# A change to a kernel

A Trainium2 kernel in raw Bass. Each change is traced through the code before it is run; then its result is given, and at the end why.

## The inputs

From the reference program:

~~~python
kernel_name = 'mk_gnn_resnorm_d4_gnn_r32_69cb88'
~~~

The reference program's inputs, by name, type and shape:

~~~text
x: float32 [3125, 128]
src: int32 [103125]
dst: int32 [103125]
edge_weight: float32 [103125]
L0_gnn_weight: float32 [128, 128]
L0_gnn_b: float32 [128]
L1_gnn_W: float32 [128, 128]
L1_gnn_att_src: float32 [4, 32]
L1_gnn_att_dst: float32 [4, 32]
L1_gnn_gat_bias: float32 [128]
L1_gnn_skip_W: float32 [128, 128]
L1_gnn_skip_b: float32 [128]
L1_gnn_ln_g: float32 [128]
L1_gnn_ln_b: float32 [128]
L2_gnn_Wq: float32 [128, 128]
L2_gnn_Wk: float32 [128, 128]
L2_gnn_Wv: float32 [128, 128]
L2_gnn_Wo: float32 [128, 128]
L3_gnn_w1_l: float32 [128, 256]
L3_gnn_w1_r: float32 [128, 256]
L3_gnn_b1: float32 [256]
L3_gnn_w2_l: float32 [256, 128]
L3_gnn_w2_r: float32 [256, 128]
L3_gnn_b2: float32 [128]
~~~

## The kernel

This version passes the check below. Parts that the changes do not touch are left out, as marked.

~~~python
from contextlib import ExitStack
import concourse.bass as bass
from concourse import mybir
F32 = mybir.dt.float32
BF16 = mybir.dt.bfloat16
I32 = mybir.dt.int32
I16 = mybir.dt.int16
ALU = mybir.AluOpType
ACT = mybir.ActivationFunctionType
AX_X = mybir.AxisListType.X
P = 128
N = 3125
D = 128
E = 103125
NT = -(-N // P)
NP = NT * P
REST = N - (NT - 1) * P
BANK = 512
CW = 400
NCW = NP // CW
HALF = NP // 2
HB = NCW // 2
UN = 5
HEADS = 4
PAIR = 64
C = D // HEADS
NCH = -(-E // P)
ECT = -(-NCH // P)
# ... lines 29 to 31 left out
WD = 3
# ... lines 33 to 35 left out
LW = 8
LAPS = 4 * (NP // (4 * WD * LW))
ROWS = LAPS * LW * WD
WT = -(-(LAPS * LW + 1) // P)
# ... lines 40 to 42 left out
RING = 2
# ... lines 44 to 46 left out
ROUNDING = 1.5 * 2 ** 23
BIG = 1.0e30
# ... lines 49 to 54 stand in the diff
        self.x = ins["x"]
        self.src = ins["src"]
        self.dst = ins["dst"]
# ... lines 58 to 63 left out
        self.L1_gnn_gat_bias = ins["L1_gnn_gat_bias"]
        self.L1_gnn_skip_W = ins["L1_gnn_skip_W"]
        self.L1_gnn_skip_b = ins["L1_gnn_skip_b"]
        self.L1_gnn_ln_g = ins["L1_gnn_ln_g"]
        self.L1_gnn_ln_b = ins["L1_gnn_ln_b"]
        self.L2_gnn_Wq = ins["L2_gnn_Wq"]
        self.L2_gnn_Wk = ins["L2_gnn_Wk"]
# ... lines 71 to 78 left out
class NormBuffers:
    def __init__(self, sb, layer):
        self.s6 = sb(f"{layer}_ln_s6", [P, NT, 6])
        self.mean = sb(f"{layer}_ln_mean", [P, NT])
        self.dif = sb(f"{layer}_ln_dif", [P, NT])
        self.var = sb(f"{layer}_ln_var", [P, NT])
        self.root = sb(f"{layer}_ln_root", [P, NT])
def edge_tables(nc, k):
    with ExitStack() as ctx:
        def sb(name, shape, dt=F32):
            return ctx.enter_context(nc.sbuf_tensor(name, shape, dt))
        def sem(name):
            return ctx.enter_context(nc.semaphore(name))
# ... lines 92 to 95 left out
        pair = sb("pair", [P, ECT, P, 2])
# ... lines 97 to 117 left out
        own = sb("own", [P, WT, 2 * P])
# ... lines 119 to 125 left out
        end = sb("end", [P, WT])
        crowd = sb("crowd", [P, WT])
        first = sb("first", [P, WT])
        more = sb("more", [P, WT])
        past = sb("past", [P, WT])
        before = sb("before", [P, WT])
        nought = sb("nought", [P, 2 * (NP - ROWS) * NP // P])
        ps = ctx.enter_context(nc.psum_tensor("ps_tab", [P, 8, BANK], F32))
# ... lines 134 to 141 left out
        block = ctx.enter_context(nc.Block())
# ... lines 143 to 219 left out
            def step(ins):
                count[0] += 1
                ins.then_inc(dve_done, 1)
                dve.wait_ge(dve_done, count[0])
# ... lines 224 to 367 left out
        def sb(name, shape, dt=F32):
            return ctx.enter_context(nc.sbuf_tensor(name, shape, dt))
        def sem(name):
            return ctx.enter_context(nc.semaphore(name))
# ... lines 372 to 375 left out
        ps = ctx.enter_context(nc.psum_tensor("bm_ps", [P, 8, BANK], F32))
        used, lows, made, copied, redo_step, redo_made, redo_used, redo_copied, redo_stored = map(
            sem, ("bm_used", "bm_lows", "bm_made", "bm_copied", "bm_redo_step", "bm_redo_made", "bm_redo_used",
                  "bm_redo_copied", "bm_redo_stored"))
        stored = [[sem(f"bm_stored{s}{h}") for h in range(2)] for s in range(2)]
        block = ctx.enter_context(nc.Block())
# ... lines 382 to 517 left out
def tile_columns(t, width=D, per_bank=4):
    return t // per_bank, (t % per_bank) * width
def flat(ps, columns=NP):
    return ps[:, :, :].rearrange("p b c -> p (b c)")[:, 0:columns]
def tiles_of(ps):
    return flat(ps).rearrange("p (t d) -> p t d", d=D)
def project(pe, ps, left, weights):
    for t in range(NT):
        b, c = tile_columns(t)
        for n, (lt, w) in enumerate(zip(left, weights)):
            last = pe.matmul(ps[:, b, c:c + D], lt[:, t * P:(t + 1) * P], w, start=n == 0, stop=True,
                             skip_group_check=n > 0)
    return last
def turn(pe, ps, nodes, ident):
    for t in range(NT):
        b, c = tile_columns(t)
        last = pe.transpose(ps[:, b, c:c + P], nodes[:, t, :], ident)
    return last
# ... lines 536 to 538 left out
        last = pe.transpose(ps[:, b, c:c + P], feats[:, t * P:(t + 1) * P], ident)
# ... lines 540 to 543 left out
class Chain:
    def __init__(self, eng, sem):
        self.eng, self.sem, self.n = eng, sem, 0
    def step(self, ins):
        self.n += 1
        ins.then_inc(self.sem, 1)
        self.eng.wait_ge(self.sem, self.n)
def normalise(dve, ch, b, src, dst, var_ready, root_ready, n):
    for t in range(NT):
        last = dve.bn_stats(b.s6[:, t, :], src[:, t, :])
# ... lines 554 to 565 left out
    wide = [P, SPLIT, D]
    src, dst = src[:, 0:SPLIT], dst[:, 0:SPLIT]
# ... lines 568 to 570 left out
def normalise_rest(act, b, src, dst, var_ready, root_ready, n):
    act.wait_ge(var_ready, 2 * n - 1)
    act.activation(b.root[:], b.var[:], ACT.Sqrt).then_inc(root_ready, 1)
    act.wait_ge(var_ready, 2 * n)
    for t in range(SPLIT, NT):
        last = act.activation(dst[:, t], src[:, t], ACT.Identity, scale=b.root[:, t:t + 1], bias=b.mean[:, t:t + 1])
    last.then_inc(root_ready, 1)
def load_rows(sp, tile, matrix, t):
    return sp.dma_start(tile.rearrange("p (t h l) -> p t h l", t=1, l=SL), matrix[:, bass.ds(t, 1)])
# ... lines 580 to 590 left out
def mean_over_edges(nc, k, name, nodes, out_t, inv_deg, load_inv):
    with ExitStack() as ctx:
        def sem(what):
            return ctx.enter_context(nc.semaphore(f"{name}_{what}"))
        ring = ctx.enter_context(nc.sbuf_tensor(f"{name}_ring", [P, UN, NP], F32))
        left = ctx.enter_context(nc.sbuf_tensor(f"{name}_left", [P, UN, D], F32))
        counts = ctx.enter_context(nc.sbuf_tensor(f"{name}_counts", [P, UN, NP], BF16))
        parts = ctx.enter_context(nc.sbuf_tensor(f"{name}_parts", [P, UN, PARTS, D], BF16))
        ps = ctx.enter_context(nc.psum_tensor(f"{name}_ps", [P, 8, BANK], F32))
        loaded = [sem(f"loaded{u}") for u in range(UN)]
# ... lines 601 to 604 left out
        block = ctx.enter_context(nc.Block())
# ... lines 606 to 612 left out
        def _(sp):
            load_tiles(sp, k.count_sr, ring, used, loaded)
            if load_inv:
                sp.dma_start(inv_deg[:], k.inv_deg_d.partition_broadcast(P)).then_inc(inv_in, 16)
        @block.gpsimd
        def _(pool):
            with pool.Fori(0, NT // UN) as lap:
                for u in range(UN):
# ... lines 621 to 624 left out
                    own = ring[:, u, bass.ds(t * P, P)]
# ... lines 626 to 650 left out
        def _(dve):
            def few():
                with dve.Fori(0, NT // UN) as lap:
                    for u in range(UN):
# ... lines 655 to 664 left out
                        dve.tensor_copy(counts[:, u, :], ring[:, u, :]).then_inc(rounded, 1)
# ... lines 666 to 668 left out
            dve.wait_ge(used, UN + NT)
            if load_inv:
# ... lines 671 to 677 stand in the diff
        def sem(name):
            return ctx.enter_context(nc.semaphore(name))
        TWO = 2
        WIDE = TWO * P
        SUPERS = -(-NT // TWO)
        LAST = SUPERS - 1
# ... lines 684 to 690 left out
        GROUPS = ((0, 12), (12, 20), (20, 25))
        PLACES = (((0, 0, 3), (1, 3, 3), (2, 6, 3), (7, 9, 3)), ((0, 12, 3), (1, 15, 3), (2, 18, 2)),
# ... lines 693 to 699 stand in the diff
        count_t = sb("gr_count_t", [P, NT, WIDE])
        r = sb("gr_r", [P, TWO, NP])
        wide_watt = sb("gr_wide_watt", [P, HEADS, P])
        e_flat = e[:].rearrange("p t c -> p (t c)")
        XT = e_flat[:, 0:NP]
        HT = e_flat[:, NP:2 * NP]
        agg = r[:, 0, :]
        T = r[:, 1, :].rearrange("p (t d) -> p t d", d=D)
        left = e_flat[:, 0:UN * D].rearrange("p (u d) -> p u d", d=D)
# ... lines 709 to 716 left out
        eps = sb("gr_eps", [P, 1])
        norm = NormBuffers(sb, "gcn")
# ... lines 719 to 724 left out
        node = sb("gr_node", [P, TWO, TWO * (C + 1)])
        ps = ctx.enter_context(nc.psum_tensor("gr_ps", [P, 8, BANK], F32))
        spread, rows_made, rows_kept = map(sem, ("gr_spread", "gr_rows_made", "gr_rows_kept"))
        gcn_in = [sem(f"gr_gcn_in{u}") for u in range(UN)]
        (weights_in, gcn_left, gcn_used, sums_by_act, sums_by_dve, layered, rectified, turned_h, normed, var_ready,
         root_ready, x_ready, x_turned, xt_out, headed, heads_out, watt_step, padded) = map(
            sem, ("gr_weights_in", "gr_gcn_left", "gr_gcn_used", "gr_sums_by_act", "gr_sums_by_dve", "gr_layered",
                  "gr_rectified", "gr_turned_h", "gr_normed", "gr_var", "gr_root", "gr_x_ready", "gr_x_turned",
                  "gr_xt_out", "gr_headed", "gr_heads_out", "gr_watt_step", "gr_padded"))
        loaded = [sem(f"gr_loaded{j}") for j in range(TWO)]
        (set_up, looped, masked, bests, small, ranged, turned, raised, weighed, summed, drained, joined, kept, turned_n,
         taken_n, stored, held, opened, levelled,
         held_sp) = map(
            sem, ("gr_set_up", "gr_looped", "gr_masked", "gr_bests", "gr_small", "gr_ranged", "gr_turned", "gr_raised",
# ... lines 739 to 744 stand in the diff
        def need(eng, what, value):
            if not isinstance(value, int) or value > 0:
                eng.wait_ge(what, value)
        def is_super(g, which):
            return isinstance(g, int) and g == which
        def width(g):
            return 1 if is_super(g, LAST) else TWO
# ... lines 752 to 763 left out
        def counts_done(g):
            return g * 5 + (2 * width(g) + 1)
        @block.sync
        def _(sp):
# ... lines 768 to 780 stand in the diff
                    for j in range(width(g + 1)):
                        load(g + 1, j)
# ... lines 783 to 790 stand in the diff
            for s, a in ((0, k.L1_gnn_att_src), (1, k.L1_gnn_att_dst)):
                sp.dma_start(att[:, s].rearrange("p h c -> p (h c)"), a.rearrange("h c -> (h c)").partition_broadcast(P)
                             ).then_inc(weights_in, 16)
            with sp.Fori(0, NT // UN) as lap:
# ... lines 795 to 807 stand in the diff
            pool.memset(eps[:], EPS_LN).then_inc(set_up, 1)
            pool.memset(heads[:], 1.0).then_inc(set_up, 1)
            with pool.Fori(0, NT // UN) as lap:
                for u in range(UN):
                    t = lap * UN + u
                    pool.wait_ge(gcn_used, t + 1)
                    pool.tensor_copy(left[:, u, :].unsqueeze(1), k.X[:, bass.ds(t, 1), :]).then_inc(gcn_left, 1)
            def super_tile(g):
                for j in range(width(g)):
                    pool.wait_ge(loaded[j], g * 16 + 16)
                    own = count[:, j, bass.ds((g * TWO + j) * P, P)]
# ... lines 819 to 828 left out
        def _(pe):
# ... lines 830 to 850 left out
            def turn_x(n):
                pe.wait_ge(x_ready, n + 1)
                for t in range(*GROUPS[n]):
                    b, c = tile_columns(t)
                    last = pe.transpose(ps[:, b, c:c + P], k.X[:, t, :], k.ident[:])
                last.then_inc(x_turned, 1)
# ... lines 857 to 997 left out
        def _(act):
# ... lines 999 to 1009 left out
            def take_counts(g, part):
# ... lines 1011 to 1016 left out
                for j in range(w if part < 2 else 1):
                    act.wait_ge(turned_n, g * 5 + (part * w + j + 1))
# ... lines 1019 to 1022 left out
                    else:
                        act.activation(count_t[:, 2 * CUT, 0:w * P], ps[:, 0, 0:w * P], ACT.Copy).then_inc(taken_n, 1)
            def drain(g, h):
                act.wait_ge(summed, g * HEADS + (h + 1))
                act.activation(out_t[:], ps[:, 7, 0:P], ACT.Copy).then_inc(drained, 1)
# ... lines 1028 to 1035 stand in the diff
                    before = h > 0 or not is_super(g, 0)
                    for i in range(PIECES):
                        power(g, h, i)
# ... lines 1039 to 1058 left out
            def deviate(n):
                tiles = slice(*GROUPS[n])
                act.wait_ge(var_ready, n + 1)
                act.activation(norm.root[:, tiles], norm.var[:, tiles], ACT.Sqrt, scale=1.0 / D, bias=eps[:]
                               ).then_inc(root_ready, 1)
            def take_x(n):
                first, end = GROUPS[n]
                act.wait_ge(x_turned, n + 1)
                act.activation(XT[:, first * P:end * P], flat(ps)[:, first * P:end * P], ACT.Copy).then_inc(xt_out, 1)
            def take_heads(n):
                act.wait_ge(headed, n + 1)
                for b, first, tiles in PLACES[n]:
                    own = slice(first, first + tiles)
# ... lines 1072 to 1111 left out
        def _(dve):
# ... lines 1113 to 1212 left out
            steps = Chain(dve, normed)
# ... lines 1214 to 1239 left out
            best(0, 1, 0)
            best(0, 1, 1)
# ... lines 1242 to 1345 stand in the diff
        def sem(name):
            return ctx.enter_context(nc.semaphore(name))
        RING = 4
        PIECES = ((4, 0, 4), (5, 4, 4), (6, 8, 4), (4, 12, 4), (5, 16, 4), (6, 20, 4), (4, 24, 1))
# ... lines 1350 to 1372 stand in the diff
                step(t, t % RING, t // RING)
        def exists(t, by):
# ... lines 1375 to 1401 stand in the diff
                halves = 1 if (first + n) * P <= HALF else 2
                pe.wait_ge(weighed, t * 2 + (2 * RING + halves))
# ... lines 1404 to 1407 left out
                last.then_inc(turned, 1)
# ... lines 1409 to 1418 left out
            def step(t, u, lap):
# ... lines 1420 to 1427 left out
                if exists(t, 2):
                    score(t + 2, u + 2, 0)
# ... lines 1430 to 1447 stand in the diff
                    half = p[:, u % 2, s * HALF:(s + 1) * HALF]
                    act.activation(half, half, ACT.Exp, scale=-1.0, bias=low[:, u % 2]).then_inc(raised, 1)
            def take(t, i):
                bank, first, n = PIECES[i]
                act.wait_ge(turned, t * NPIECE + (2 * NPIECE + i + 1))
                act.activation(pt[:, i, 0:n * P], ps[:, bank, 0:n * P], ACT.Copy).then_inc(taken, 1)
            def step(t, u, lap):
                for i in range(3):
                    take(t, i)
                if exists(t, 2):
                    mask(t + 2, (u + 2) % RING, lap + (u + 2) // RING)
                if exists(t, 1):
# ... lines 1460 to 1467 stand in the diff
        def _(dve):
# ... lines 1469 to 1474 stand in the diff
                if s == 0:
                    hold(dve, turned, t * NPIECE + NPIECE, held)
                dve.tensor_tensor_reduce(
                    out=p[:, u % 2, s * HALF:(s + 1) * HALF].rearrange("p (b c) -> p b c", c=CW), in0=ps[:, 0:HB, 0:CW],
                    in1=closed[:, u % 2, s * HALF:(s + 1) * HALF].rearrange("p (b c) -> p b c", c=CW),
                    scale=1.0, scalar=3.0e38, op0=ALU.add, op1=ALU.min, accum_out=low_u[:, u % 2, s:s + 1]
                    ).then_inc(bounds, 1)
            def bound(t, u):
                dve.wait_ge(bounds, t * 2 + 4)
                dve.tensor_tensor(low[:, u % 2], low_u[:, u % 2, 0:1], low_u[:, u % 2, 1:2], ALU.min
                                  ).then_inc(bounded, 1)
# ... lines 1486 to 1492 stand in the diff
                dve.wait_ge(weighed, t * 2 + (2 * RING + 2))
                dve.tensor_copy(z[:, bass.ds(t, 1), :], z_u[:, u % 2].unsqueeze(1))
# ... lines 1495 to 1501 stand in the diff
                    bound(t + 1, u + 1)
                    weigh(t + 1, u + 1, 0)
                    weigh(t + 1, u + 1, 1)
                if exists(t, 2):
                    lowest(t + 2, u + 2, 0)
# ... lines 1507 to 1512 stand in the diff
            bound(0, 0)
            weigh(0, 0, 0)
# ... lines 1515 to 1518 left out
            dve.wait_ge(kept, NT + 1)
def finish_attention(nc, k, acc_t, z, deg):
    with ExitStack() as ctx:
        def sb(name, shape, dt=F32):
            return ctx.enter_context(nc.sbuf_tensor(name, shape, dt))
        def sem(name):
            return ctx.enter_context(nc.semaphore(name))
# ... lines 1526 to 1529 left out
        inv = sb("fa_inv", [P, NT])
# ... lines 1531 to 1533 left out
        T = sb("fa_t", [P, NT, D])
        b = NormBuffers(sb, "att")
        ps = ctx.enter_context(nc.psum_tensor("fa_ps", [P, 8, BANK], F32))
        loaded, joined, copied, projected, chain, var_ready, root_ready, x_ready, x_turned = map(
# ... lines 1538 to 1541 left out
        block = ctx.enter_context(nc.Block())
        @block.sync
        def _(sp):
            sp.dma_start(wv[:], k.L2_gnn_Wv).then_inc(loaded, 16)
            sp.dma_start(wo[:], k.L2_gnn_Wo).then_inc(loaded, 16)
            sp.wait_ge(deg_copied, 1)
            sp.dma_start(k.inv_deg_d.rearrange("(t p) -> t p", p=P), inv_t[:]).then_inc(stored, 16)
            sp.wait_ge(stored, 16)
# ... lines 1550 to 1563 left out
        def _(act):
            for n, joint in enumerate((wv_t, wvo)):
                act.wait_ge(joined, n + 1)
                act.activation(joint[:], ps[:, n, 0:D], ACT.Copy).then_inc(copied, 1)
            normalise_rest(act, b, T, k.X, var_ready, root_ready, 1)
            act.wait_ge(x_turned, 1)
            act.activation(k.XT[:, 0:NP], flat(ps), ACT.Copy)
        @block.vector
        def _(dve):
            ch = Chain(dve, chain)
# ... lines 1574 to 1592 left out
        def sb(name, shape, dt=F32):
            return ctx.enter_context(nc.sbuf_tensor(name, shape, dt))
        def sem(name):
            return ctx.enter_context(nc.semaphore(name))
# ... lines 1597 to 1603 left out
        ps = ctx.enter_context(nc.psum_tensor("sh_ps", [P, 8, BANK], F32))
        loaded, made, hid, y_made, y_out, own_made = map(
            sem, ("sh_loaded", "sh_made", "sh_hid", "sh_y_made", "sh_y_out", "sh_own_made"))
        block = ctx.enter_context(nc.Block())
# ... lines 1608 to 1637 left out
        def _(dve):
            dve.wait_ge(y_made, 1)
            dve.tensor_copy(Y[:], tiles_of(ps)).then_inc(y_out, 1)
# ... lines 1641 to 1649 left out
def finish_sage(nc, k, agg, own_t):
    with ExitStack() as ctx:
        def sb(name, shape, dt=F32):
            return ctx.enter_context(nc.sbuf_tensor(name, shape, dt))
        def sem(name):
            return ctx.enter_context(nc.semaphore(name))
        T = sb("fs_t", [P, NT, D])
        b = NormBuffers(sb, "sage")
        ps = ctx.enter_context(nc.psum_tensor("fs_ps", [P, 8, BANK], F32))
        chain, z_ready, gated, turned, var_ready, root_ready, x_ready, stored = map(
            sem, ("fs_chain", "fs_z", "fs_gated", "fs_turned", "fs_var", "fs_root", "fs_x", "fs_stored"))
        block = ctx.enter_context(nc.Block())
        @block.vector
        def _(dve):
            ch = Chain(dve, chain)
            dve.tensor_tensor(agg[:], agg[:], own_t[:], ALU.add).then_inc(z_ready, 1)
            dve.wait_ge(turned, 1)
            ch.step(dve.tensor_tensor(T[:], tiles_of(ps), k.X[:], ALU.add))
            normalise(dve, ch, b, T[:], T[:], var_ready, root_ready, 1)
            dve.sem_inc(x_ready, 1)
        @block.scalar
        def _(act):
            act.wait_ge(z_ready, 1)
            act.activation(agg[:], agg[:], ACT.Sigmoid).then_inc(gated, 1)
            normalise_rest(act, b, T, T, var_ready, root_ready, 1)
        @block.tensor
        def _(pe):
            pe.wait_ge(gated, 1)
            turn_back(pe, ps, agg, k.ident[:]).then_inc(turned, 1)
        @block.sync
        def _(sp):
            sp.wait_ge(x_ready, 1)
            sp.dma_start(k.out[0:(NT - 1) * P, :].rearrange("(t p) d -> p t d", p=P), T[:, 0:NT - 1, :]
                         ).then_inc(stored, 16)
            sp.dma_start(k.out[(NT - 1) * P:N, :], T[0:REST, NT - 1, :]).then_inc(stored, 16)
            sp.wait_ge(stored, 32)
def clear_semaphores(nc):
    free = nc.free_semaphores
    assert len(free) == max(free) - min(free) + 1
    with nc.Block() as block:
        @block.gpsimd
        def _(pool):
            pool.sem_clear(range(min(free), max(free) + 1))
def program(nc, ins, out):
    k = Kernel(ins, out)
    def dram(name, shape, dt=F32):
        return nc.dram_tensor(name, shape, dt, kind="Internal").ap()
    k.pairs_d = dram("edge_pairs", (2 * NCH * P,))
    adj = dram("adjacency", (2 * NP * NP,))
    k.adj_w = adj[0:2 * ROWS * NP].rearrange("(w p c) -> p w c", p=KEYS, c=2 * SL)
    k.adj_rest = adj[2 * ROWS * NP:2 * NP * NP].rearrange("(p c) -> p c", p=P)
    by_part = adj.rearrange("(t p h v l) -> v p t h l", p=P, h=HI, v=2, l=SL)
# ... lines 1702 to 1708 stand in the diff
            return ctx.enter_context(nc.sbuf_tensor(name, shape, dt))
        k.X = sb("X", [P, NT, D])
        k.ident = sb("ident", [P, P])
        k.zeros = sb("zeros", [P, CW], BF16)
        with ExitStack() as edges:
            def esb(name, shape, dt=F32):
                return edges.enter_context(nc.sbuf_tensor(name, shape, dt))
            k.chunk_in = [ctx.enter_context(nc.semaphore(f"chunk_in{b}")) for b in range(BATCHES)]
            k.own_in = [ctx.enter_context(nc.semaphore(f"own_in{b}")) for b in range(BATCHES)]
# ... lines 1718 to 1725 left out
            k.low_grid = esb("low_grid", [P, SL, 2], I16)
            edge_tables(nc, k)
# ... lines 1728 to 1748 stand in the diff
            finish_sage(nc, k, agg, own_t)
_INS = ["x", "src", "dst", "edge_weight", "L0_gnn_weight", "L0_gnn_b", "L1_gnn_W", "L1_gnn_att_src",
        "L1_gnn_att_dst", "L1_gnn_gat_bias", "L1_gnn_skip_W", "L1_gnn_skip_b", "L1_gnn_ln_g", "L1_gnn_ln_b",
# ... lines 1752 to 1768 left out
~~~

## The check

Each version is built for the chip and then run in the instruction-level simulator with its race detector on. The run must end, and the outputs must be finite and agree with the reference within bounds. A version can fail by a data race, a semaphore race, a deadlock, NaN or inf, wrong values, a read of memory that it has not written, or a refusal by the build. The simulator fills memory that was never written with NaN and refuses most reads of bytes that still belong to an earlier tile.

## Change 1, to the kernel above

~~~diff
--- before.py
+++ after.py
@@ -49,6 +49,7 @@
 EXACT = 256
 EPS_LN = 1e-5
 SPLIT = 14
+FULL_NODES = (NT - 1) * (C + 1)
 class Kernel:
     def __init__(self, ins, out):
         self.out = out
@@ -671,7 +672,7 @@
                 dve.wait_ge(inv_in, 16)
             dve.tensor_tensor(out_t[:].rearrange("p (b c) -> p b c", c=CW), ps[:, :, 0:CW],
                               inv_deg[:].rearrange("p (b c) -> p b c", c=CW), ALU.mult)
-def gcn_gat_rows(nc, k, heads, cols, e):
+def gcn_gat_rows(nc, k, heads, cols, e, count):
     with ExitStack() as ctx:
         def sb(name, shape, dt=F32):
             return ctx.enter_context(nc.sbuf_tensor(name, shape, dt))
@@ -693,7 +694,6 @@
                   ((4, 20, 3), (5, 23, 2)))
         PER_BANK = BANK // P
         TURNS = NT // PER_BANK + 1
-        count = sb("gr_count", [P, TWO, NP])
         closed = sb("gr_closed", [P, TWO, NP], BF16)
         big = sb("gr_big", [P, 1])
         src_rows = sb("gr_src_rows", [P, HEADS, NP])
@@ -739,6 +739,7 @@
                   "gr_weighed", "gr_summed", "gr_drained", "gr_joined", "gr_kept", "gr_turned_n", "gr_taken_n",
                   "gr_stored", "gr_held", "gr_opened", "gr_levelled", "gr_held_sp"))
         node_stored = [sem(f"gr_node_stored{i}") for i in range(TWO)]
+        nodes_in, next_in = sem("gr_nodes_in"), sem("gr_next_in")
         block = ctx.enter_context(nc.Block())
         counts_out = k.count_sr.rearrange("(b p) c -> p b c", p=P)
         both = k.ident[0:ROWS, :].rearrange("p (q c) -> p q c", c=PAIR)[:, :, 0:C + 1]
@@ -768,13 +769,18 @@
             def load(g, j):
                 load_rows(sp, count[:, j, :], k.count_rs, g * TWO + j).then_inc(loaded[j], 16)
             def store_node(g, h):
-                n = width(g) * (C + 1)
+                n = TWO * (C + 1)
                 hold(sp, kept, g * HEADS + (h + 1), held_sp)
                 sp.dma_start(k.node_d[:, h, bass.ds(g * (TWO * (C + 1)), n)], node[:, h % TWO, 0:n]
                              ).then_inc(node_stored[h % TWO], 16)
             def super_tile(g):
                 if not is_super(g, 0):
                     store_node(g - 1, HEADS - 1)
+                if is_super(g, LAST):
+                    for i in range(TWO):
+                        sp.wait_ge(node_stored[i], LAST * TWO * 16)
+                    sp.dma_start(count[:, 1, 0:HEADS * FULL_NODES].rearrange("p (h c) -> p h c", h=HEADS), k.node_d
+                                 ).then_inc(nodes_in, 16)
                 hold(sp, turned_n, counts_done(g), held_sp)
                 hold(sp, masked, g * TWO + width(g), held_sp)
                 if not is_super(g, LAST):
@@ -783,8 +789,9 @@
                 hold(sp, taken_n, counts_done(g), held_sp)
                 w = width(g) * P
                 sp.dma_start(counts_out[:, :, bass.ds(g * WIDE, w)], count_t[:, :, 0:w]).then_inc(stored, 16)
-                for h in range(HEADS - 1):
-                    store_node(g, h)
+                if not is_super(g, LAST):
+                    for h in range(HEADS - 1):
+                        store_node(g, h)
             sp.dma_start(gcn_w[:], k.L0_gnn_weight).then_inc(weights_in, 16)
             sp.dma_start(gcn_bias[:], k.L0_gnn_b.rearrange("(p a) -> p a", a=1)).then_inc(weights_in, 16)
             sp.dma_start(mixing[:, 0:D], k.L1_gnn_W).then_inc(weights_in, 16)
@@ -795,13 +802,16 @@
                 for u in range(UN):
                     sp.wait_ge(gcn_used, lap * UN + (u + 1))
                     load_rows(sp, ring[u], k.weight_rs, lap * UN + u).then_inc(gcn_in[u], 16)
+            sp.dma_start(k.skip_w[:], k.L1_gnn_skip_W).then_inc(next_in, 16)
+            for n, v in enumerate((k.L1_gnn_gat_bias, k.L1_gnn_skip_b, k.L1_gnn_ln_g, k.L1_gnn_ln_b)):
+                sp.dma_start(k.vecs[:, n], v.partition_broadcast(P)).then_inc(next_in, 16)
+            for n, v in enumerate((k.L2_gnn_Wq, k.L2_gnn_Wk)):
+                sp.dma_start(k.wqk[:, n], v).then_inc(next_in, 16)
             load(0, 0)
             load(0, 1)
             each_super(sp, super_tile)
-            store_node(LAST, HEADS - 1)
             sp.wait_ge(stored, SUPERS * 16)
-            for i in range(TWO):
-                sp.wait_ge(node_stored[i], SUPERS * TWO * 16)
+            sp.wait_ge(nodes_in, 16)
         @block.gpsimd
         def _(pool):
             pool.memset(big[:], BIG).then_inc(set_up, 1)
@@ -1028,8 +1038,12 @@
             def keep(g, h):
                 w = width(g)
                 act.wait_ge(joined, g * HEADS + (h + 1))
-                need(act, node_stored[h % TWO], (g * TWO + h // TWO) * 16)
-                act.activation(node[:, h % TWO, 0:w * (C + 1)], ps[:, 6, 0:w * (C + 1)], ACT.Copy).then_inc(kept, 1)
+                if is_super(g, LAST):
+                    place = k.last_node[:, h, :]
+                else:
+                    need(act, node_stored[h % TWO], (g * TWO + h // TWO) * 16)
+                    place = node[:, h % TWO, :]
+                act.activation(place, ps[:, 6, 0:w * (C + 1)], ACT.Copy).then_inc(kept, 1)
             def super_tile(g):
                 for h in range(HEADS):
                     g0, h0 = (g, h - 1) if h else (g - 1, HEADS - 1)
@@ -1242,104 +1256,12 @@
             level(0, 0)
             each_super(dve, super_tile)
             weigh_rest(LAST, HEADS - 1)
-def finish_gat(nc, k):
-    with ExitStack() as ctx:
-        def sb(name, shape, dt=F32):
-            return ctx.enter_context(nc.sbuf_tensor(name, shape, dt))
-        def sem(name):
-            return ctx.enter_context(nc.semaphore(name))
-        XT = sb("fg_xt", [P, NP])
-        node = sb("fg_node", [P, HEADS, NT, C + 1])
-        inv = sb("fg_inv", [P, HEADS * NT])
-        T = sb("fg_t", [P, NT, D])
-        x_b = sb("fg_x_b", [P, NT, D])
-        w = sb("fg_w", [D, D])
-        vecs = sb("fg_vecs", [P, 4, D])
-        b = NormBuffers(sb, "gat")
-        ps = ctx.enter_context(nc.psum_tensor("fg_ps", [P, 8, BANK], F32))
-        loaded, turned, copied, projected, chain, var_ready, root_ready = map(
-            sem, ("fg_loaded", "fg_turned", "fg_copied", "fg_projected", "fg_chain", "fg_var", "fg_root"))
-        block = ctx.enter_context(nc.Block())
-        @block.sync
-        def _(sp):
-            sp.dma_start(node[:].rearrange("p h t c -> p h (t c)"), k.node_d).then_inc(loaded, 16)
-            sp.dma_start(w[:], k.L1_gnn_skip_W).then_inc(loaded, 16)
-            for n, v in enumerate((k.L1_gnn_gat_bias, k.L1_gnn_skip_b, k.L1_gnn_ln_g, k.L1_gnn_ln_b)):
-                sp.dma_start(vecs[:, n], v.partition_broadcast(P)).then_inc(loaded, 16)
-        @block.tensor
-        def _(pe):
-            turn(pe, ps, k.X, k.ident[:]).then_inc(turned, 1)
-            pe.wait_ge(copied, 1)
-            pe.wait_ge(loaded, 96)
-            project(pe, ps, [XT], [w[:]]).then_inc(projected, 1)
-        @block.scalar
-        def _(act):
-            act.wait_ge(turned, 1)
-            act.activation(XT[:], flat(ps), ACT.Copy).then_inc(copied, 1)
-            normalise_rest(act, b, T, T, var_ready, root_ready, 1)
-            normalise_rest(act, b, T, k.X, var_ready, root_ready, 2)
-        @block.vector
-        def _(dve):
-            ch = Chain(dve, chain)
-            wide = [P, NT, D]
-            dve.wait_ge(loaded, 96)
-            ch.step(dve.tensor_tensor(vecs[:, 0], vecs[:, 0], vecs[:, 1], ALU.add))
-            ch.step(dve.tensor_tensor(x_b[:], k.X[:], vecs[:, 3].unsqueeze(1).to_broadcast(wide), ALU.add))
-            by_head = node[:].rearrange("p h t c -> p (h t) c")
-            ch.step(dve.tensor_scalar(inv[:], by_head[:, :, C], 1e-16, None, ALU.add))
-            ch.step(dve.reciprocal(inv[:], inv[:]))
-            for h in range(HEADS):
-                ch.step(dve.tensor_tensor(T[:, :, h * C:(h + 1) * C], node[:, h, :, 0:C],
-                                          inv[:, h * NT:(h + 1) * NT].unsqueeze(2).to_broadcast([P, NT, C]), ALU.mult))
-            ch.step(dve.tensor_tensor(T[:], T[:], vecs[:, 0].unsqueeze(1).to_broadcast(wide), ALU.add))
-            dve.wait_ge(projected, 1)
-            ch.step(dve.tensor_tensor(T[:], T[:], tiles_of(ps), ALU.add))
-            normalise(dve, ch, b, T[:], T[:], var_ready, root_ready, 1)
-            ch.step(dve.tensor_tensor(T[:], T[:], vecs[:, 2].unsqueeze(1).to_broadcast(wide), ALU.mult))
-            ch.step(dve.tensor_tensor(T[:], T[:], x_b[:], ALU.add))
-            normalise(dve, ch, b, T[:], k.X[:], var_ready, root_ready, 2)
-def attention_project(nc, k, QN, KT):
-    with ExitStack() as ctx:
-        wq = ctx.enter_context(nc.sbuf_tensor("ap_wq", [D, D], F32))
-        wk = ctx.enter_context(nc.sbuf_tensor("ap_wk", [D, D], F32))
-        ps = ctx.enter_context(nc.psum_tensor("ap_ps", [P, 8, BANK], F32))
-        loaded = ctx.enter_context(nc.semaphore("ap_loaded"))
-        turned = ctx.enter_context(nc.semaphore("ap_turned"))
-        flipped = ctx.enter_context(nc.semaphore("ap_flipped"))
-        made = ctx.enter_context(nc.semaphore("ap_made"))
-        copied = ctx.enter_context(nc.semaphore("ap_copied"))
-        block = ctx.enter_context(nc.Block())
-        @block.sync
-        def _(sp):
-            sp.dma_start(wq[:], k.L2_gnn_Wq).then_inc(loaded, 16)
-            sp.dma_start(wk[:], k.L2_gnn_Wk).then_inc(loaded, 16)
-        @block.tensor
-        def _(pe):
-            turn(pe, ps, k.X, k.ident[:]).then_inc(turned, 1)
-            pe.wait_ge(flipped, 2)
-            pe.wait_ge(loaded, 32)
-            for n, w in enumerate((wq, wk)):
-                for b in range(NCW):
-                    if n:
-                        pe.wait_ge(copied, b + 1)
-                    pe.matmul(ps[:, b, 0:CW], w[:], k.XT[:, b * CW:(b + 1) * CW], start=True, stop=True
-                              ).then_inc(made, 1)
-        @block.scalar
-        def _(act):
-            act.wait_ge(turned, 1)
-            act.activation(k.XT[:, 0:4 * BANK], flat(ps)[:, 0:4 * BANK], ACT.Copy).then_inc(flipped, 1)
-            for b in range(NCW):
-                act.wait_ge(made, b + 1)
-                act.activation(QN[:, b * CW:(b + 1) * CW], ps[:, b, 0:CW], ACT.Copy, scale=-float(D) ** -0.5
-                               ).then_inc(copied, 1)
-        @block.vector
-        def _(dve):
-            dve.wait_ge(turned, 1)
-            dve.tensor_copy(k.XT[:, 4 * BANK:NP], flat(ps)[:, 4 * BANK:NP]).then_inc(flipped, 1)
-            for b in range(NCW):
-                dve.wait_ge(made, NCW + b + 1)
-                dve.tensor_copy(KT[:, b * CW:(b + 1) * CW], ps[:, b, 0:CW])
-def attend_rows(nc, k, QN, KT, acc_t, z, deg):
+            dve.wait_ge(next_in, 7 * 16)
+            dve.wait_ge(turned_n, counts_done(LAST))
+            dve.wait_ge(masked, LAST * TWO + 1)
+            dve.tensor_tensor(count[:, 0].rearrange("p (t d) -> p t d", d=D), k.X[:],
+                              k.vecs[:, 3].unsqueeze(1).to_broadcast([P, NT, D]), ALU.add)
+def attend_rows(nc, k, acc_t, z, deg, pair):
     with ExitStack() as ctx:
         def sb(name, shape, dt=F32):
             return ctx.enter_context(nc.sbuf_tensor(name, shape, dt))
@@ -1350,23 +1272,42 @@
         NPIECE = len(PIECES)
         FREE_AT = (0, 0, 0, 1, 2, 3, 4)
         LAPS = NT // RING - 1
-        counts = sb("ar_counts", [P, RING, NP])
+        GROUPS = ((0, 12), (12, 20), (20, 25))
+        CHUNKS = ((0, 1, 2), (3, 4, 5), (6, 7))
+        CHUNK_BANK = (0, 1, 2, 3, 4, 7, 5, 6)
+        QN = sb("ar_qn", [P, NP])
+        more = sb("ar_counts", [P, RING - 2, NP])
+        counts = [more[:, 0], more[:, 1], pair[:, 0], pair[:, 1]]
         left = sb("ar_left", [P, RING, P])
         closed = sb("ar_closed", [P, 2, NP], BF16)
         big = sb("ar_big", [P, 1])
+        eps = sb("ar_eps", [P, 1])
+        spare = sb("ar_spare", [P, 1])
         p = sb("ar_p", [P, 2, NP])
         low_u = sb("ar_low_u", [P, 2, 2])
         low = sb("ar_low", [P, 2, 1])
         z_u = sb("ar_z_u", [P, 2, 2])
         pt = sb("ar_pt", [P, NPIECE, BANK])
+        wqk_t = sb("ar_wqk_t", [D, 2, D])
+        joint = sb("ar_joint", [D, D])
+        inv = sb("ar_inv", [P, HEADS, NT])
+        norm = NormBuffers(sb, "gat")
+        T = p[:, 0].rearrange("p (t d) -> p t d", d=D)
+        x_b = pair[:, 0].rearrange("p (t d) -> p t d", d=D)
+        node = pair[:, 1, 0:HEADS * FULL_NODES].rearrange("p (h t c) -> p h t c", h=HEADS, c=C + 1)
         ps = ctx.enter_context(nc.psum_tensor("ar_ps", [P, 8, BANK], F32))
         loaded = [sem(f"ar_loaded{u}") for u in range(RING)]
         (big_set, left_ready, masked, scored, bounds, bounded, raised, weighed, turned, taken, summed, kept,
          held) = map(sem, ("ar_big_set", "ar_left_ready", "ar_masked", "ar_scored", "ar_bounds", "ar_bounded",
                            "ar_raised", "ar_weighed", "ar_turned", "ar_taken", "ar_summed", "ar_kept", "ar_held"))
+        (w_turned, w_out, joined, joint_out, old_turned, old_out, projected, chain, nodes_used, x_b_used, var_ready,
+         root_ready, mean_ready, centred, x_ready, x_turned, xt_out, query_made, query_out) = map(
+            sem, ("ar_w_turned", "ar_w_out", "ar_joined", "ar_joint_out", "ar_old_turned", "ar_old_out", "ar_projected",
+                  "ar_chain", "ar_nodes_used", "ar_x_b_used", "ar_var", "ar_root", "ar_mean", "ar_centred", "ar_x_ready",
+                  "ar_x_turned", "ar_xt_out", "ar_query_made", "ar_query_out"))
         block = ctx.enter_context(nc.Block())
-        def each_tile_of(eng, step):
-            with eng.Fori(0, LAPS) as lap:
+        def each_tile_of(eng, step, first=0):
+            with eng.Fori(first, LAPS) as lap:
                 for u in range(RING):
                     step(lap * RING + u, u, lap)
             for t in range(LAPS * RING, NT):
@@ -1375,27 +1316,66 @@
             return not isinstance(t, int) or t + by < NT
         @block.sync
         def _(sp):
-            def load(t, u, lap):
-                sp.wait_ge(weighed, t * 2 + 2)
-                load_rows(sp, counts[:, u, :], k.count_rs, t).then_inc(loaded[u], 16)
-            each_tile_of(sp, load)
+            def load(t, u):
+                load_rows(sp, counts[u], k.count_rs, t).then_inc(loaded[u], 16)
+            load(0, 0)
+            load(1, 1)
+            sp.wait_ge(nodes_used, 1)
+            load(3, 3)
+            sp.wait_ge(x_b_used, len(GROUPS))
+            load(2, 2)
+            with sp.Fori(0, LAPS) as lap:
+                for u in range(RING):
+                    t = lap * RING + u
+                    sp.wait_ge(weighed, t * 2 + (2 * RING + 2))
+                    load(t + RING, u)
+            for t in range(LAPS * RING, NT - RING):
+                sp.wait_ge(weighed, t * 2 + (2 * RING + 2))
+                load(t + RING, t % RING)
         @block.gpsimd
         def _(pool):
             pool.memset(big[:], BIG).then_inc(big_set, 1)
+            pool.memset(eps[:], EPS_LN).then_inc(big_set, 1)
             def copy(t, u, lap):
                 pool.wait_ge(scored, t * 2 + 2)
                 pool.tensor_copy(left[:, u, :], QN[:, bass.ds(t * P, P)]).then_inc(left_ready, 1)
-            each_tile_of(pool, copy)
+            for t in range(RING):
+                pool.wait_ge(query_out, min(NCW, -(-(t + 1) * P // CW)))
+                copy(t, t, 0)
+            pool.wait_ge(query_out, NCW)
+            each_tile_of(pool, copy, 1)
         @block.tensor
         def _(pe):
             pe.sem_inc(scored, 2 * RING)
             pe.sem_inc(turned, 2 * NPIECE)
+            def turn_old(n):
+                for t in range(*GROUPS[n]):
+                    b, c = tile_columns(t)
+                    last = pe.transpose(ps[:, b, c:c + P], k.X[:, t, :], k.ident[:])
+                last.then_inc(old_turned, 1)
+            def skip(n):
+                pe.wait_ge(old_out, n + 1)
+                for t in range(*GROUPS[n]):
+                    b, c = tile_columns(t)
+                    last = pe.matmul(ps[:, b, c:c + D], k.XT[:, t * P:(t + 1) * P], k.skip_w[:], start=True, stop=True)
+                last.then_inc(projected, 1)
+            def turn_x(n):
+                pe.wait_ge(x_ready, n + 1)
+                for t in range(*GROUPS[n]):
+                    b, c = tile_columns(t)
+                    last = pe.transpose(ps[:, b, c:c + P], k.X[:, t, :], k.ident[:])
+                last.then_inc(x_turned, 1)
+            def queries(n):
+                pe.wait_ge(xt_out, n + 1)
+                for b in CHUNKS[n]:
+                    pe.matmul(ps[:, CHUNK_BANK[b], 0:CW], joint[:], k.XT[:, b * CW:(b + 1) * CW], start=True, stop=True
+                              ).then_inc(query_made, 1)
             def score(t, u, s):
                 pe.wait_ge(left_ready, t + 1)
                 pe.wait_ge(bounds, t * 2 + (s + 2))
                 for b in range(HB):
                     cols = slice(s * HALF + b * CW, s * HALF + (b + 1) * CW)
-                    last = pe.matmul(ps[:, b, 0:CW], left[:, u % RING, :], KT[:, cols], start=True, stop=True)
+                    last = pe.matmul(ps[:, b, 0:CW], left[:, u % RING, :], k.XT[:, cols], start=True, stop=True)
                 last.then_inc(scored, 1)
             def turn_piece(t, u, i):
                 bank, first, n = PIECES[i]
@@ -1430,18 +1410,36 @@
                 turn_piece(t, u, 6)
                 for i in range(3, NPIECE):
                     gather(t, i)
+            for n in range(2):
+                last = pe.transpose(ps[:, 7, n * D:(n + 1) * D], k.wqk[:, n], k.ident[:])
+            last.then_inc(w_turned, 1)
+            for n in range(len(GROUPS)):
+                turn_old(n)
+            pe.wait_ge(w_out, 1)
+            pe.matmul(ps[:, 7, 2 * D:3 * D], wqk_t[:, 0], wqk_t[:, 1], start=True, stop=True).then_inc(joined, 1)
+            for n in range(len(GROUPS)):
+                skip(n)
+            pe.wait_ge(joint_out, 1)
+            turn_x(0)
+            queries(0)
+            turn_x(1)
+            queries(1)
+            pe.wait_ge(query_out, 5)
             score(0, 0, 0)
+            turn_x(2)
+            queries(2)
             score(0, 0, 1)
             score(1, 1, 0)
+            pe.wait_ge(query_out, NCW)
             each_tile_of(pe, step)
         @block.scalar
         def _(act):
             act.sem_inc(taken, NPIECE)
-            act.wait_ge(big_set, 1)
             def mask(t, u, lap):
                 act.wait_ge(loaded[u], lap * 16 + 16)
-                act.wait_ge(bounds, t * 2 + 1)
-                act.activation(closed[:, u % 2], counts[:, u, :], ACT.Relu, scale=-BIG, bias=big[:]).then_inc(masked, 1)
+                if not isinstance(t, int) or t > 1:
+                    act.wait_ge(bounds, t * 2 + 1)
+                act.activation(closed[:, u % 2], counts[u], ACT.Relu, scale=-BIG, bias=big[:]).then_inc(masked, 1)
             def raise_halves(t, u):
                 act.wait_ge(bounded, t + 1)
                 for s in range(2):
@@ -1460,8 +1458,49 @@
                     raise_halves(t + 1, u + 1)
                 for i in range(3, NPIECE):
                     take(t, i)
+            def take_turned(n, turned_by, out):
+                first, end = GROUPS[n]
+                act.wait_ge(turned_by, n + 1)
+                act.activation(k.XT[:, first * P:end * P], flat(ps)[:, first * P:end * P], ACT.Copy).then_inc(out, 1)
+            def deviate(layer, n):
+                tiles = slice(*GROUPS[n])
+                act.wait_ge(var_ready, layer * len(GROUPS) + n + 1)
+                act.activation(norm.root[:, tiles], norm.var[:, tiles], ACT.Sqrt, scale=1.0 / D, bias=eps[:]
+                               ).then_inc(root_ready, 1)
+            def normalise_tiles(layer, n, dst, ready):
+                act.wait_ge(mean_ready, layer * len(GROUPS) + n + 1)
+                for t in range(*GROUPS[n]):
+                    last = act.activation(dst[:, t], T[:, t], ACT.Identity, scale=norm.root[:, t:t + 1],
+                                          bias=norm.mean[:, t:t + 1])
+                last.then_inc(ready, 1)
+            def take_queries(n):
+                for b in CHUNKS[n]:
+                    act.wait_ge(query_made, b + 1)
+                    act.activation(QN[:, b * CW:(b + 1) * CW], ps[:, CHUNK_BANK[b], 0:CW], ACT.Copy).then_inc(query_out, 1)
+            act.wait_ge(big_set, 2)
+            act.activation(spare[:], eps[:], ACT.Sqrt)
+            act.wait_ge(w_turned, 1)
+            act.activation(wqk_t[:].rearrange("p n d -> p (n d)"), ps[:, 7, 0:2 * D], ACT.Copy).then_inc(w_out, 1)
+            for n in range(len(GROUPS)):
+                take_turned(n, old_turned, old_out)
+            act.wait_ge(joined, 1)
+            act.activation(joint[:], ps[:, 7, 2 * D:3 * D], ACT.Copy, scale=-float(D) ** -0.5).then_inc(joint_out, 1)
             mask(0, 0, 0)
+            for n in range(len(GROUPS)):
+                deviate(0, n)
+                normalise_tiles(0, n, T, centred)
             mask(1, 1, 0)
+            deviate(1, 0)
+            normalise_tiles(1, 0, k.X, x_ready)
+            take_turned(0, x_turned, xt_out)
+            deviate(1, 1)
+            take_queries(0)
+            take_turned(1, x_turned, xt_out)
+            deviate(1, 2)
+            take_queries(1)
+            take_turned(2, x_turned, xt_out)
+            act.activation(spare[:], eps[:], ACT.Exp)
+            take_queries(2)
             raise_halves(0, 0)
             each_tile_of(act, step)
         @block.vector
@@ -1469,6 +1508,56 @@
             dve.sem_inc(bounds, 2)
             dve.sem_inc(weighed, 2 * RING)
             dve.sem_inc(kept, 1)
+            steps = Chain(dve, chain)
+            def begin_sums():
+                steps.step(dve.tensor_tensor(k.vecs[:, 0], k.vecs[:, 0], k.vecs[:, 1], ALU.add))
+                dve.tensor_scalar(inv[:, :, 0:NT - 1], node[:, :, :, C], 1e-16, None, ALU.add)
+                steps.step(dve.tensor_scalar(inv[:, :, NT - 1:NT], k.last_node[:, :, C:C + 1], 1e-16, None, ALU.add))
+                steps.step(dve.reciprocal(inv[:], inv[:]))
+                for h in range(HEADS):
+                    last = dve.tensor_tensor(T[:, 0:NT - 1, h * C:(h + 1) * C], node[:, h, :, 0:C],
+                                             inv[:, h, 0:NT - 1].unsqueeze(2).to_broadcast([P, NT - 1, C]), ALU.mult)
+                last.then_inc(nodes_used, 1)
+                steps.step(dve.tensor_tensor(T[:, NT - 1].rearrange("p (h c) -> p h c", c=C), k.last_node[:, :, 0:C],
+                                             inv[:, :, NT - 1:NT].to_broadcast([P, HEADS, C]), ALU.mult))
+                steps.step(dve.tensor_tensor(T, T, k.vecs[:, 0].unsqueeze(1).to_broadcast([P, NT, D]), ALU.add))
+            def add_skip(n):
+                own = slice(*GROUPS[n])
+                dve.wait_ge(projected, n + 1)
+                steps.step(dve.tensor_tensor(T[:, own], T[:, own], tiles_of(ps)[:, own], ALU.add))
+            def measure_norm(n):
+                first, end = GROUPS[n]
+                own = slice(first, end)
+                for t in range(first, end):
+                    last = dve.bn_stats(norm.s6[:, t, :], T[:, t, :])
+                steps.step(last)
+                dve.tensor_tensor(norm.mean[:, own], norm.s6[:, own, 1], norm.s6[:, own, 4], ALU.add)
+                dve.tensor_tensor(norm.dif[:, own], norm.s6[:, own, 1], norm.s6[:, own, 4], ALU.subtract)
+                steps.step(dve.tensor_tensor(norm.var[:, own], norm.s6[:, own, 2], norm.s6[:, own, 5], ALU.add))
+                steps.step(dve.scalar_tensor_tensor(norm.dif[:, own], norm.dif[:, own], D / 4.0, norm.dif[:, own], ALU.mult,
+                                                    ALU.mult))
+                dve.tensor_tensor(norm.var[:, own], norm.var[:, own], norm.dif[:, own], ALU.add).then_inc(var_ready, 1)
+            def centre(layer, n):
+                own = slice(*GROUPS[n])
+                dve.wait_ge(root_ready, layer * len(GROUPS) + n + 1)
+                steps.step(dve.reciprocal(norm.root[:, own], norm.root[:, own]))
+                dve.scalar_tensor_tensor(norm.mean[:, own], norm.mean[:, own], -0.5, norm.root[:, own], ALU.mult, ALU.mult
+                                         ).then_inc(mean_ready, 1)
+            def gain(n):
+                own = slice(*GROUPS[n])
+                wide = [P, GROUPS[n][1] - GROUPS[n][0], D]
+                dve.wait_ge(centred, n + 1)
+                steps.step(dve.tensor_tensor(T[:, own], T[:, own], k.vecs[:, 2].unsqueeze(1).to_broadcast(wide), ALU.mult))
+                steps.step(dve.tensor_tensor(T[:, own], T[:, own], x_b[:, own], ALU.add))
+                dve.sem_inc(x_b_used, 1)
+            def finish_norm(n):
+                first, end = GROUPS[n]
+                dve.wait_ge(mean_ready, len(GROUPS) + n + 1)
+                dve.wait_ge(x_ready, n)
+                for t in range(first, end):
+                    last = dve.tensor_scalar(k.X[:, t, :], T[:, t, :], norm.root[:, t:t + 1], norm.mean[:, t:t + 1],
+                                             ALU.mult, ALU.add)
+                last.then_inc(x_ready, 1)
             def lowest(t, u, s):
                 hold(dve, masked, t + 1, held)
                 hold(dve, scored, t * 2 + (2 * RING + s + 1), held)
@@ -1486,7 +1575,7 @@
             def weigh(t, u, s):
                 dve.wait_ge(raised, t * 2 + (s + 1))
                 half = slice(s * HALF, (s + 1) * HALF)
-                dve.tensor_tensor_reduce(out=p[:, u % 2, half], in0=p[:, u % 2, half], in1=counts[:, u % RING, half],
+                dve.tensor_tensor_reduce(out=p[:, u % 2, half], in0=p[:, u % 2, half], in1=counts[u % RING][:, half],
                                          scale=1.0, scalar=0.0, op0=ALU.mult, op1=ALU.add,
                                          accum_out=z_u[:, u % 2, s:s + 1]).then_inc(weighed, 1)
             def keep(t, u):
@@ -1495,7 +1584,7 @@
                 dve.wait_ge(summed, t + 1)
                 dve.tensor_copy(acc_t[:, bass.ds(t * P, P)], ps[:, 7, 0:P]).then_inc(kept, 1)
             def measure(t, u):
-                dve.tensor_reduce(deg[:, bass.ds(t, 1)], counts[:, u % RING, :], AX_X, ALU.add)
+                dve.tensor_reduce(deg[:, bass.ds(t, 1)], counts[u % RING], AX_X, ALU.add)
             def step(t, u, lap):
                 if exists(t, 1):
                     lowest(t + 1, u + 1, 1)
@@ -1507,6 +1596,27 @@
                 keep(t, u)
                 if exists(t, 2):
                     measure(t + 2, u + 2)
+            begin_sums()
+            add_skip(0)
+            measure_norm(0)
+            add_skip(1)
+            centre(0, 0)
+            measure_norm(1)
+            add_skip(2)
+            centre(0, 1)
+            measure_norm(2)
+            centre(0, 2)
+            gain(0)
+            measure_norm(0)
+            gain(1)
+            centre(1, 0)
+            measure_norm(1)
+            gain(2)
+            centre(1, 1)
+            finish_norm(1)
+            measure_norm(2)
+            centre(1, 2)
+            finish_norm(2)
             lowest(0, 0, 0)
             measure(0, 0)
             lowest(0, 0, 1)
@@ -1702,7 +1812,7 @@
     k.count_rs = by_part[0]
     k.weight_rs = by_part[1]
     k.count_sr = dram("count_by_source", (NP, NP))
-    k.node_d = dram("gat_node_sums", (P, HEADS, NT * (C + 1)))
+    k.node_d = dram("gat_node_sums", (P, HEADS, FULL_NODES))
     k.inv_deg_d = dram("inv_deg_d", (NP,))
     with ExitStack() as ctx:
         def sb(name, shape, dt=F32):
@@ -1728,21 +1838,23 @@
             build_matrices(nc, k)
         deg = sb("deg", [P, NT])
         k.many = sb("many", [1, 1], I32)
+        k.skip_w = sb("skip_w", [D, D])
+        k.vecs = sb("vecs", [P, 4, D])
+        k.wqk = sb("wqk", [D, 2, D])
+        k.last_node = sb("last_node", [P, HEADS, C + 1])
+        pair = sb("count_pair", [P, 2, NP])
         with (nc.sbuf_tensor("heads", [P, HEADS, NT, C + 1], F32) as heads,
               nc.sbuf_tensor("att_cols", [P, 3 * HEADS, NT], F32) as cols,
               nc.sbuf_tensor("exponentials", [P, NT, 2 * P], F32) as e):
-            gcn_gat_rows(nc, k, heads, cols, e)
-        finish_gat(nc, k)
+            gcn_gat_rows(nc, k, heads, cols, e, pair)
+        clear_semaphores(nc)
         k.XT = sb("XT", [P, NP])
-        clear_semaphores(nc)
-        with (nc.sbuf_tensor("QN", [P, NP], F32) as QN, nc.sbuf_tensor("KT", [P, NP], F32) as KT,
-              nc.sbuf_tensor("acc_t", [P, NP], F32) as acc_t, nc.sbuf_tensor("att_z", [P, NT, 2], F32) as z):
-            attention_project(nc, k, QN, KT)
-            attend_rows(nc, k, QN, KT, acc_t, z, deg)
+        with nc.sbuf_tensor("acc_t", [P, NP], F32) as acc_t, nc.sbuf_tensor("att_z", [P, NT, 2], F32) as z:
+            attend_rows(nc, k, acc_t, z, deg, pair)
             finish_attention(nc, k, acc_t, z, deg)
         clear_semaphores(nc)
-        with (nc.sbuf_tensor("inv_deg", [P, NP], F32) as inv_deg, nc.sbuf_tensor("Y", [P, NT, D], F32) as Y,
-              nc.sbuf_tensor("own_t", [P, NP], F32) as own_t, nc.sbuf_tensor("agg3", [P, NP], F32) as agg):
+        inv_deg, own_t = pair[:, 0], pair[:, 1]
+        with nc.sbuf_tensor("Y", [P, NT, D], F32) as Y, nc.sbuf_tensor("agg3", [P, NP], F32) as agg:
             mean_over_edges(nc, k, "sage1", k.X, agg, inv_deg, load_inv=True)
             sage_hidden(nc, k, agg, Y, own_t)
             mean_over_edges(nc, k, "sage2", Y, agg, inv_deg, load_inv=False)
~~~

### Trace

1. Hunks in order.
- `FULL_NODES = (NT-1)*(C+1)` = 24*33 = 792.
- `gcn_gat_rows` takes `count` as an argument; `gr_count` is gone, and `nodes_in` and `next_in` are new.
- SP: `store_node` has a fixed width of 66. The last super loads `node_d` into `count[:, 1]`, and seven weight DMAs are added.
- ACT `keep` writes `k.last_node` for LAST.
- DVE ends the block by writing k.X + ln_b into `count[:, 0]`.
- `finish_gat` and `attention_project` are removed, and their work becomes a prologue in `attend_rows` with `GROUPS`, `CHUNK_BANK` and 19 semaphores. The counts ring is two new slots plus `pair`, KT becomes `k.XT`, and T lives in `p[:, 0]`.
- Program: `node_d` shrinks, four small tensors and `count_pair` are allocated, `clear_semaphores` moves, and `inv_deg` and `own_t` become views of `pair`.

2. `node_d` round trip. SUPERS = 13 and LAST = 12. Stores run g = 0..11 at column g*66, ending at 792, the new width. Each parity gets two stores per g, so 12*2*16 = 384 in all, and SP waits `LAST * TWO * 16` = 384 on both semaphores before reading DRAM. `store_node(g - 1, HEADS - 1)` for g-1 = 11 comes first. The full count means landed data, as the Trainium skill's DMA page says. The destination is 4*792 = 3168 of 3200 columns.

3. Is `count[:, 1]` free by then? Super 11 held `turned_n` at `counts_done(11)` and `masked` at 24 before `load(12, 0)`, and LAST has width 1. Those are the guards that every reload of either half uses. The exact readers in left-out DVE lines are not visible; printed code multiplies through `count_t` storage after `taken_n`. Nothing printed touches half 1 later.

4. ACT `keep`. For g < 12 the place has 66 columns and the source w*33 = 66. For LAST, `k.last_node[:, h, :]` has 33 columns and w = 1. SP no longer waits on LAST's `kept`, but it no longer reads those bytes either. `need` for g = 11, h = 3 asks (22+1)*16 = 368, covered by the earlier stores. No cycle: SP waits for ACT's keep(11, 3), which depends on stores already issued.

5. DVE tail. `next_in`: 1+4+2 = 7 DMAs, and 7*16 is awaited. `turned_n` at 60+3 = 63 and `masked` at 25 match all of LAST's reads of half 0 by PE and ACT. Pool's use of `own` precedes scoring of that tile. The result is read only after the block ends, as the old KT copies without an increment were. The deleted waits of `finish_gat` (loaded 96) are replaced by `next_in` and `nodes_in`.

6. Prologue PSUM. PE writes the turned wqk to bank 7 columns 0:256, and ACT drains them (`w_out`) before `joined` goes to 256:384 in the same bank. turn_old groups use banks 0-2, 3-4 and 5-6. `skip(n)` rewrites a group after `old_out` n+1, and DVE reads it after `projected`. `turn_x(n)` needs `x_ready` n+1, which comes after DVE's add_skip of that group. Queries use banks 0,1,2, then 3,4,7 after `joint_out`, then 5,6. `score(0,0,0)` writes banks 0-3 after `query_out` 5, so chunks 0..4 are drained; chunk 5 is in bank 7, apart. Turned pieces in banks 4-6 come after `query_out` 8. No bank pair overlaps.

7. Columns. Chunks 0-2 need XT below 1200, and group 0 gives 1536. Chunks 3-5 need 2400, and 2560 is ready. The first score needs 1600. Overwriting XT by `take_turned(0, x_turned, ...)` follows PE's turn_x(0), itself behind all skips; the Trainium skill's TensorE page says matmuls complete in order.

8. Could the three-engine prologue lock? DVE publishes var 1; ACT root 1; DVE mean 1; var 2; ACT normalises group 0, root 2; likewise 3. gain(0), var 4, gain(1). ACT does mask(1,1,0), which no longer asks for bounds 3, then root 4. DVE mean 4, var 5, gain(2), then waits for root 5. ACT first does x_ready 1 and takes turn_x(0), which PE supplies, then root 5. DVE mean 5, x_ready 2, var 6. ACT takes queries 0 and turn 1, then root 6. DVE x_ready 3. PE waits `query_out` 5, which ACT's take_queries(1) gives. It drains.

9. `x_ready` has two incrementers. DVE's `dve.wait_ge(x_ready, n)` with n = 1 forces ACT's increment first, so turn_x(0) can only be met by ACT. That same wait protects `p[:, 0]`: ACT's last read of T precedes `lowest(0, 0, 0)`.

10. Norm buffers. Layer 1's `measure_norm(0)` overwrites mean and var of group 0 after `centred` 1, when ACT is finished with them. `mean_ready` reaches 4 only at centre(1,0). Same-engine reads after writes sit behind `steps.step`, or, for `mean` in `finish_norm`, behind the `mean_ready` wait; for the `mean` that `measure_norm` writes, the later step's completion covers it on the in-order DVE.

11. Ring slots. load(3,3) into `pair[:, 1]` waits `nodes_used`, incremented on the fourth head's multiply, the last reader of `node`. load(2,2) into `pair[:, 0]` waits three `x_b_used`, each after its gain step. Loop: t=0 waits weighed 10 = 8+2, then loads 4; t=19 loads 23; the tail t=20 waits 50 and loads 24 into slot 0. mask(2) needs loaded[2], and SP's wait is met before any weigh.

12. Pool. Copies 0..3 wait `query_out` 1,1,1,2: columns 128, 256, 384 and 512 of 400-wide chunks. `scored` is preset to 8, so 2..8 pass. Lap 1 starts at t=4 with scored 10 from tile 0.

13. Algebra. The transposes give WqT and WkT; the matmul gives Wq WkT; queries give its transpose times XT; scores are X Wq WkT XT scaled by -D^-0.5, as before. `begin_sums` handles 24 tiles from `node` and tile 24 from `last_node`, with shapes [P,4,24] and [P,4,1] agreeing. Two layer norms follow with the gain and x_b residual, as removed.

14. Operands. DVE reads one PSUM input per instruction, Pool touches only SBUF, and all are fp32. Space: `attend_rows` totals about 166,000 bytes. In `gcn_gat_rows` growth is 512+2048+1024+528 = 4112 bytes; printed tensors come to about 201,000 of about 212,800, and left-out ones cannot be added, so this stays a modest risk. In the sage part the views are written (inv load, sage_hidden) before being read; the left-out lines of `sage_hidden` take `own_t` by slice presumably, which is not settled here.

15. Weighing: no ordering gap or cycle was found. The riskiest new access is `lowest(0, 0, 0)` over T in `p[:, 0]`, closed by `dve.wait_ge(x_ready, n)` in `finish_norm`. The reload of `pair[:, 0]` is closed by `sp.wait_ge(x_b_used, len(GROUPS))`. The residue is space in the GAT section. A pass is forecast.

Verdict before the run: it passes the check (chance of passing: 82 in 100).

### Result

The version passed the check. It also gave the right result on a Trainium2 chip.

## Why change 1 passed

A near version failed with a data race:

~~~text
RaceCondition: Single-core race (core 0)
WRITE(ar_low) without proper synchronization with prior op WRITE(ar_low) which is Activation instruction #1881, but this WRITE is only synchronized with Activation instructions through #1880.
Prior Instruction I-7046 : ACT Activation out=[dt.float32@ar_low_set:[[2, 128], [1, 1]]] in=[dt.float32@ar_eps_set:[[1, 128], [1, 1]], 0, 1, 0] func=ActivationFunctionType.Exp 
Current Instruction I-7534 : DVE TensorTensor wait:S[ar_bounds]>=4 out=[dt.float32@ar_low_set:[[2, 128], [1, 1]]] in=[dt.float32@ar_low_u_set:[[4, 128], [1, 1]], dt.float32@ar_low_u_set+1:[[4, 128], [1, 1]]] op=AluOpType.min  update:S[ar_bounded]++1
~~~

From that version to this one:

~~~diff
--- before.py
+++ after.py
@@ -1283,4 +1283,5 @@
         big = sb("ar_big", [P, 1])
         eps = sb("ar_eps", [P, 1])
+        spare = sb("ar_spare", [P, 1])
         p = sb("ar_p", [P, 2, NP])
         low_u = sb("ar_low_u", [P, 2, 2])
@@ -1478,5 +1479,5 @@
                     act.activation(QN[:, b * CW:(b + 1) * CW], ps[:, CHUNK_BANK[b], 0:CW], ACT.Copy).then_inc(query_out, 1)
             act.wait_ge(big_set, 2)
-            act.activation(low[:, 0], eps[:], ACT.Sqrt)
+            act.activation(spare[:], eps[:], ACT.Sqrt)
             act.wait_ge(w_turned, 1)
             act.activation(wqk_t[:].rearrange("p n d -> p (n d)"), ps[:, 7, 0:2 * D], ACT.Copy).then_inc(w_out, 1)
@@ -1499,5 +1500,5 @@
             take_queries(1)
             take_turned(2, x_turned, xt_out)
-            act.activation(low[:, 0], eps[:], ACT.Exp)
+            act.activation(spare[:], eps[:], ACT.Exp)
             take_queries(2)
             raise_halves(0, 0)
~~~

The table-warming `act.activation(spare[:], eps[:], ACT.Exp)` carries no increment, and no wait of DVE before `bound(0, 0)` covers it. It is safe from other engines because `spare` is its own tensor, `ar_spare`, which nothing on another engine reads or writes.

The near version sent the same result to `low[:, 0]`. The message names that write, Activation #1881 with `Exp` into `ar_low`, and the DVE `min` into `ar_low` that waits only for `ar_bounds` at 4. That is `bound(0, 0)`.

DVE itself increments `bounds`. Before it, `lowest(0, 0, 1)` waits for `scored` at 10. `score(0, 0, 1)` follows `queries(2)`, which waits for `xt_out` at 3, signalled by `take_turned(2, x_turned, xt_out)`, the ACT instruction just before `Exp`. This is likely the #1880 that the message says DVE is synchronised through. The completions after `Exp`, from `take_queries(2)`, gate PE and Pool work for later scores, not this `bound`.

The rule comes from the message: two engines' writes to the same bytes need a wait that covers the earlier write. A late `Exp` could replace the row minimum on a chip (not run for the near version).

The rest of the prologue holds as well: `dve.wait_ge(x_ready, n)` in `finish_norm(1)` puts ACT's last read of T before DVE reuses `p[:, 0]`.

The trace in hindsight. Steps 6 to 11, on banks, the three-engine order and buffer reuse, carried the forecast, and their numbers recount correctly. No step examined the unsignalled ACT write into `spare`, the place where the near version broke.

Step 14 is false in "about 201,000": the printed GAT-section tensors sum to 202,712 bytes. It is also false in "all are fp32": `closed` is BF16, and DVE reads it in `lowest`.

Step 3 is false in "printed code multiplies through `count_t` storage": the printed lines only fill `count_t` on ACT and store it by SP; the multiply is left out.

Steps 3, 5 ("Pool's use of `own` precedes scoring") and 14 ("presumably") rested on left-out lines. The pass settles for the checker the doubts over space, the reuse of `count` and the `own_t` view.

To carry over. When an activation is added only to warm a table, check that no other instruction uses its output bytes, or that a wait or an explicit drain covers each earlier use before it runs and its own completion before each later use. A signal from the instruction just before it does not.
